# A change to a kernel

A Trainium2 kernel in raw Bass for eight cores. Each change is traced through the code before it is run; then its result is given, and at the end why.

## The inputs

From the reference program:

~~~python
kernel_name = 'mk_seq_postln_d1_jaxref_r8_8a362b'
~~~

The reference program's inputs, by name, type and shape, before any split over the cores:

~~~text
L0_attn_x: float32 [16, 512, 128]
L0_attn_Wq: float32 [128, 128]
L0_attn_bq: float32 [128]
L0_attn_Wk: float32 [128, 128]
L0_attn_bk: float32 [128]
L0_attn_Wv: float32 [128, 128]
L0_attn_bv: float32 [128]
L0_attn_Wo: float32 [128, 128]
L0_attn_bo: float32 [128]
L0_attn_Wks: float32 [128]
L0_attn_bks: float32 []
L0_ffn_gate_w: float32 [8, 128]
L0_ffn_w1: float32 [8, 128, 128]
L0_ffn_w2: float32 [8, 128, 128]
L0_ffn_w3: float32 [8, 128, 128]
L0_ffn_w1s: float32 [1, 128, 128]
L0_ffn_w2s: float32 [1, 128, 128]
L0_ffn_w3s: float32 [1, 128, 128]
~~~

## The kernel

This version passes the check below. Parts that the changes do not touch are left out, as marked.

~~~python
from contextlib import ExitStack
import numpy as np
import concourse.bass as bass
from concourse import mybir
ALU = mybir.AluOpType
ACT = mybir.ActivationFunctionType
F32 = mybir.dt.float32
BF16 = mybir.dt.bfloat16
F32R = mybir.dt.float32r
AX_X = mybir.AxisListType.X
CORES = 8
P = 128
BATCH, T, C = 16, 512, 128
SEQS = BATCH // CORES
HEADS = 16
HS = C // HEADS
KEEP = 64
QB = 64
NBLK = T // QB
NCAND = NBLK - 1
TURNS = SEQS * NBLK
EXPERTS = 8
# ... lines 23 to 28 left out
SCALE = 1.0 / HS ** 0.5
EPS = 1e-5
MASKED = -1e30
KVS = 2 * C + 1
HALVES = 2
SLOTS = HEADS // HALVES
PAIRS = SLOTS // 2
GRP = 4
VW = C + 2 * HS
VRING = 3
KRING = 3
# ... lines 40 to 46 stand in the diff
    r = np.arange(P)[:, None]
    c = np.arange(P)[None, :]
    u = r % QB
    t = {
        "ident": (r == c),
        "before": (r < c),
# ... lines 53 to 58 stand in the diff
        "odd": (r // HS % 2 == np.arange(2)[None, :]),
        "head": (r // HS % SLOTS == np.arange(SLOTS)[None, :]),
    }
    return np.concatenate([np.asarray(t[n], np.float32).reshape(P, w) for n, w in CONST_PARTS], axis=1)
def post_ln_layer(nc, x, x_t, wq_t, bq, w_kvs, b_kvs, wo_t, bo, gate_t, w1, w3, w2, consts, out):
    gate_dram = nc.dram_tensor("gate_dram", (UNITS, EXPERTS, UTOK), F32, kind="Internal").ap()
    with ExitStack() as ctx:
        def sb(name, shape, dt=F32):
            return ctx.enter_context(nc.sbuf_tensor(name, shape, dt))
        def bank(name):
            return ctx.enter_context(nc.psum_tensor(name, [P, 512], F32))
        def sem(name):
            return ctx.enter_context(nc.semaphore(name))
        table = sb("table", [P, sum(w for _, w in CONST_PARTS)])
        at, tables = 0, {}
        for n, w in CONST_PARTS:
            tables[n] = table[:, at:at + w]
            at += w
        ident = tables["ident"]
        ident_bf = sb("ident_bf", [P, P], BF16)
# ... lines 79 to 84 stand in the diff
        wkvs_sb = sb("wkvs_sb", [P, KVS])
        bias_all = sb("bias_all", [P, KVS])
        bias_new = sb("bias_new", [P, KVS])
        wo2 = sb("wo2", [P, 2, C])
        bo_sb = sb("bo_sb", [P, C])
        gate_w = sb("gate_w", [P, EXPERTS])
        w_hi = sb("w_hi", [P, 2, NE, HIDDEN], F32R)
        w_lo = sb("w_lo", [P, 2, NE, HIDDEN], F32R)
# ... lines 93 to 110 stand in the diff
        perm = sb("perm", [P, KEEP])
# ... lines 112 to 118 stand in the diff
        z1 = sb("z1", [P, UNITS, UT, C])
        stats = sb("stats", [P, 2, UT, 6])
        mv = sb("mv", [P, 2, UT, 2])
# ... lines 122 to 126 left out
        x1 = sb("x1", [P, UNITS, UT, C])
# ... lines 128 to 139 left out
        gate_b = [sb("gate_b", [P, EXPERTS, UTOK]),
                  qbd_bf[:].rearrange("p s k j q -> p (s k j q)").bitcast(F32).rearrange("p (e t) -> p e t", e=EXPERTS)]
        n_in = 2 * NE * HIDDEN
        arrivals = gate_b[0][:].rearrange("p e t -> p (e t)")
# ... lines 144 to 150 stand in the diff
        y_sb = xn_sb[:].rearrange("p s t c -> p (s t) c").rearrange("p (u j) c -> p u j c", j=UT)
        bank_a = [bank("bank_a0"), bank("bank_a1")]
        bank_b = [bank("bank_b0"), bank("bank_b1")]
# ... lines 154 to 160 stand in the diff
        gate_out = sem("gate_out")
        gate_in = [sem("gate_in0"), sem("gate_in1")]
        y_out = sem("y_out")
        q_done, kv_done, tp_done, count_done = sem("q_done"), sem("kv_done"), sem("tp_done"), sem("count_done")
        a_done, b_done, o_done, y_done = sem("a_done"), sem("b_done"), sem("o_done"), sem("y_done")
        x1t_done, logit_done, gatet_done = sem("x1t_done"), sem("logit_done"), sem("gatet_done")
# ... lines 167 to 173 stand in the diff
        tables_ready, ones_zeroed = sem("tables_ready"), sem("ones_zeroed")
        qbf_ready, qhi_ready, q_lo_done = sem("qbf_ready"), sem("qhi_ready"), sem("q_lo_done")
        kvs_ready, ties_done, beats_ready = sem("kvs_ready"), sem("ties_done"), sem("beats_ready")
        perm_ready, mask_ready, max_ready = sem("perm_ready"), sem("mask_ready"), sem("max_ready")
        rden_done, attn_ready, z1_ready = sem("rden_done"), sem("attn_ready"), sem("z1_ready")
        stats_done, mv_ready, x1_ready = sem("stats_done"), sem("mv_ready"), sem("x1_ready")
# ... lines 180 to 199 stand in the diff
                eng.wait_ge(s, count)
        def turn_of(i):
            return i % SEQS, i // SEQS
        def cand_of(k):
# ... lines 204 to 211 stand in the diff
            half = TILES // UNITS
            return t // half, half * s + t % half
        def mask_of(s, k):
            return mask0[:] if k == 0 else mask[:, s, k - 1, :]
        def banks_of(n):
            return bank_a if n % 2 == 0 else bank_b
# ... lines 218 to 220 left out
        @block.sync
        def _(sp):
            sp.dma_start(xt_sb[:, 0, :], x_t[0]).then_inc(xt_in[0], 16)
# ... lines 224 to 233 stand in the diff
                sp.wait_ge(gate_out, 16 * u + 16)
                if u == 0:
                    sp.wait_ge(w_lo_ready, len(W_PIECES))
                    sp.wait_ge(wo2_ready, 1)
                else:
                    sp.wait_ge(a_done, HALVES * TURNS)
                for part, e in enumerate((slice(0, GATES_FIRST), slice(GATES_FIRST, EXPERTS))):
                    sp.dma_start(gate_b[u][:, e, :].rearrange("p e t -> p (e t)"),
# ... lines 242 to 244 left out
            for u in range(UNITS):
                sp.wait_ge(y_ready, u + 1)
                for s in range(SEQS):
                    sp.dma_start(out[s].rearrange("(t p) c -> p t c", p=P)[:, half * u:half * (u + 1), :],
                                 y_sb[:, u, half * s:half * (s + 1), :]).then_inc(y_out, 16)
            sp.wait_ge(y_out, 16 * UNITS * SEQS)
        @block.gpsimd
# ... lines 252 to 273 stand in the diff
                pool.tensor_copy(
                    vals[:, s, c % VRING].rearrange("p (r w) -> p r w", w=VW)[:, :, 0:C].rearrange(
                        "p r (g m) -> p r g m", g=GRP)[:, :, :, 0:2 * HS],
                    kvs[:, s, c % 2, C:2 * C].rearrange("p (g r i) -> p r g i", g=GRP, r=2)).then_inc(vals_ready, 1)
            def weigh(i):
                pool.wait_ge(exp_done, HALVES * i + 2)
                e = probs[0:QB, i % 2]
                pool.tensor_tensor(e, e, tables["times"][0:QB, :].unsqueeze(1).to_broadcast([QB, HEADS, QB]),
                                   ALU.mult).then_inc(weighted, 1)
            def inverse_deviation(u, sets, moments_ready, added, ready):
                pool.wait_ge(moments_ready, u + 1)
                pool.tensor_tensor(var[:, sets], mv[:, sets, :, 1], eps[:], ALU.add).then_inc(added, 1)
                pool.wait_ge(added, u + 1)
                pool.tensor_tensor(rstd[:, sets], var[:, sets], minus_half[:], ALU.pow).then_inc(ready, 1)
            def scale_x(n):
# ... lines 289 to 293 left out
                wait(pool, x_lo_ready[n % 2], n // 2)
                pool.tensor_tensor(x_of(n), x1t[:, u, :], gate_b[u][:, ORDER[e], :], ALU.mult).then_inc(xe_ready, 1)
            def lower_x(n):
# ... lines 297 to 322 stand in the diff
                if 0 <= i - W_LO_AT < len(W_PIECES):
                    w, of = W_PIECES[i - W_LO_AT]
                    pool.wait_ge(w_hi_ready, i - W_LO_AT + 1)
                    pool.tensor_tensor(w_lo[:, w, of, :], w_in[:, w, of, :], w_hi[:, w, of, :], ALU.subtract).then_inc(w_lo_ready, 1)
# ... lines 327 to 338 left out
        def _(pe):
            def mm(out_, lhs, rhs, start=True, stop=True):
                return pe.matmul(out_, lhs, rhs, start=start, stop=stop, skip_group_check=True)
            m_read = [q_lo_done, 0]
            def use_bank_m(reader, count_after):
                wait(pe, *m_read)
                m_read[:] = reader, count_after
            def queries(s):
                pe.wait_ge(xt_in[s], 16)
                use_bank_m(q_lo_done, s + 1)
                mm(bank_m[:], wq_sb[:], xt_sb[:, s, :]).then_inc(q_done, 1)
            def project(s, c):
                if c == 1:
                    pe.wait_ge(xt_in[s], 16)
                    mm(bank_kv[s][:, 0:KVS], xt_sb[:, s, 0:P], wkvs_sb[:]).then_inc(kv_done, 1)
                    return
                pe.wait_ge(mask_ready, nth(s, c - 1))
                mm(bank_kv[s][KEEP:P, 0:KVS], xt_sb[:, s, QB * c:QB * (c + 1)], wkvs_sb[:])
                pe.wait_ge(perm_ready, nth(s, c - 1))
                mm(bank_kv[s][0:KEEP, 0:KVS], perm[:], kvs[:, s, (c - 1) % 2, :]).then_inc(kv_done, 1)
# ... lines 359 to 365 stand in the diff
                mm(bank_kv[s][:, 3 * P:4 * P], seen_bf[:], beats[:], stop=False)
                mm(bank_kv[s][:, 3 * P:4 * P], ident_bf[:], future_bf[:], start=False).then_inc(count_done, 1)
# ... lines 368 to 402 stand in the diff
                s, k = turn_of(i)
                c = cand_of(k)
                wait(pe, attn_ready, i)
                pe.wait_ge(vals_ready, nth(s, c))
                pe.wait_ge(exp_done, HALVES * i + 2)
                if k == 0:
                    pe.wait_ge(weighted, s + 1)
                for col in range(2):
                    for r in range(2):
                        for g in range(GRP):
                            rows = slice(32 * g, 32 * g + 32)
                            lhs = ones_pair[:, r, :] if col else vals[:, s, c % VRING, C * r + 32 * g:C * r + 32 * g + 32]
                            h = 4 * g + 2 * r
                            last = mm(bank_o[rows, P * col:P * (col + 1)], lhs,
                                      probs[:, i % 2, h:h + 2, :].rearrange("p h q -> p (h q)"),
                                      start=col == 0 and r == 0, stop=r == 1)
                last.then_inc(o_done, 1)
            def project_out(s, t):
                n = nth_tile(s, t)
                pe.wait_ge(attn_ready, SEQS * (2 * t + 1) + s + 1)
# ... lines 423 to 425 left out
                for h in range(2):
                    last = mm(bank_m[:, 0:C], attn[:, s, h].rearrange("p k q -> p (k q)"), wo2[:, h, :],
                              start=h == 0, stop=h == 1)
                last.then_inc(y_done, 1)
            def turn_x1(u):
                pe.wait_ge(x1_ready, u + 1)
                use_bank_m(x1t_ready, u + 1)
                for t in range(UT):
                    last = pe.transpose(bank_m[:, t * P:(t + 1) * P], x1[:, u, t, :], ident)
                last.then_inc(x1t_done, 1)
            def gate_logits(u):
                use_bank_m(lsub_ready, u + 1)
                for t in range(UT):
                    last = mm(bank_m[:, EXPERTS * t:EXPERTS * (t + 1)], x1t[:, u, t * P:(t + 1) * P], gate_w[:])
                last.then_inc(logit_done, 1)
            def turn_gates(u):
                pe.wait_ge(gate_ready, u + 1)
                use_bank_m(gate_rows_ready, u + 1)
                for t in range(UT):
                    last = pe.transpose(bank_m[0:EXPERTS, t * P:(t + 1) * P], gate[:, t, :], ident)
                last.then_inc(gatet_done, 1)
            def up(n):
                e = ORDER[n % NE]
                if n == 0:
                    pe.wait_ge(max_ready, HALVES * TURNS)
                    pe.wait_ge(w_lo_ready, len(W_PIECES))
                elif n == 1:
                    pe.wait_ge(exp_done, HALVES * TURNS)
# ... lines 454 to 456 left out
                hi, lo = x_hi[:, n % 2, :], x_lo[:, n % 2, :]
                for w, (bank_, done) in enumerate(zip(banks_of(n), (g_done, u_done))):
                    mm(bank_[:], w_hi[:, w, e, :], hi, stop=False)
                    mm(bank_[:], w_hi[:, w, e, :], lo, start=False, stop=False)
                    mm(bank_[:], w_lo[:, w, e, :], hi, start=False).then_inc(done, 1)
            def down(n):
                u, e = n // NE, n % NE
# ... lines 464 to 470 stand in the diff
                if e == NE - 1:
                    last.then_inc(ffn_done, 1)
            pe.wait_ge(wq_in, 16 * N_WQ)
            queries(0)
            pe.wait_ge(wkvs_in, 16)
            for s in range(SEQS):
                project(s, 1)
            pe.wait_ge(table_in, 16)
            turn(0, 1)
            pe.wait_ge(tables_ready, 1)
            for i in range(TURNS + 2):
                s, k = turn_of(i)
                s1, k1 = turn_of(i - 1)
                if 1 <= i and k1 + 2 <= NCAND:
                    turn(s1, k1 + 2)
                if i < TURNS:
                    logits_a(i)
                if i == 0:
                    queries(1)
                if i == 14:
                    turn_gates(0)
                if i < TURNS and k < NCAND:
                    count(s, k + 1)
                if 1 <= i <= TURNS:
# ... lines 495 to 504 stand in the diff
                    turn_x1(0)
                if i == 13:
                    gate_logits(0)
# ... lines 508 to 521 left out
                    turn_gates(1)
        @block.scalar
        def _(act):
# ... lines 525 to 559 stand in the diff
                               bank_b[g][:], ACT.Exp, scale=SCALE).then_inc(exp_done, 1)
            def copy_x1t(u):
                act.wait_ge(x1t_done, u + 1)
                act.wait_ge(kv_done, nth(SEQS - 1, NCAND))
                act.activation(x1t[:, u], bank_m[:], ACT.Copy).then_inc(x1t_ready, 1)
# ... lines 565 to 567 left out
            def copy_gates(u):
                act.wait_ge(gatet_done, u + 1)
                wait(act, gate_out, 16 * u)
# ... lines 571 to 577 stand in the diff
                else:
                    act.wait_ge(x1t_ready, n // NE + 1)
                act.activation(x_hi[:, n % 2, :], x_of(n), ACT.Copy).then_inc(x_hi_ready, 1)
            def tanh(n):
                act.wait_ge(g_done, n + 1)
                if n < 2:
# ... lines 584 to 605 stand in the diff
                    w, of = W_PIECES[i - W_HI_AT]
                    act.wait_ge(weights_in, 16 * N_WEIGHTS)
                    act.activation(w_hi[:, w, of, :], w_in[:, w, of, :], ACT.Copy).then_inc(w_hi_ready, 1)
# ... lines 609 to 623 left out
                    copy_gates(1)
        @block.vector
# ... lines 626 to 631 stand in the diff
            dve.wait_ge(table_in, 16)
            dve.tensor_copy(ident_bf[:], ident)
# ... lines 634 to 655 stand in the diff
                own = kvs[:, s, c % 2, 2 * C:KVS]
# ... lines 657 to 686 stand in the diff
                dve.reciprocal(rden[:].rearrange("p h q -> p (h q)"), bank_o[:, P:2 * P]).then_inc(rden_done, 1)
                dve.wait_ge(rden_done, i + 1)
                if k >= 2 and k % 2 == 0:
                    dve.wait_ge(y_done, nth_tile(s, k // 2 - 1))
                dve.tensor_tensor(attn[:, s, :, k % 2, :], bank_o[:, 0:P].rearrange("p (h q) -> p h q", h=2), rden[:],
                                  ALU.mult).then_inc(attn_ready, 1)
            def residual(s, t):
# ... lines 694 to 698 left out
                dve.tensor_tensor(z1[:, u, j, :], bank_m[:, 0:C], xn_sb[:, s, t, :], ALU.add).then_inc(z1_ready, 1)
            def moments(u, sets, z, summed, ready):
# ... lines 701 to 703 left out
                for t in range(UT):
                    last = dve.bn_aggr(mv[:, sets, t, :], stats[:, sets, t, :])
                last.then_inc(ready, 1)
# ... lines 707 to 709 left out
            def norm1(u):
                dve.wait_ge(rstd_ready, u + 1)
                for t in range(UT):
                    last = dve.tensor_scalar(x1[:, u, t, :], z1[:, u, t, :], mv[:, 0, t, 0:1], rstd[:, 0, t:t + 1],
                                             ALU.subtract, ALU.mult)
                last.then_inc(x1_ready, 1)
            def norm2_moments(u):
                dve.wait_ge(ffn_done, u + 1)
                dve.tensor_tensor(z2[:, u], bank_kv[u][:].rearrange("p (t c) -> p t c", c=C), x1[:, u], ALU.add).then_inc(z2_ready, 1)
                dve.wait_ge(z2_ready, u + 1)
                moments(u, 1, z2[:, u], stats2_done, mv2_ready)
            def norm2(u):
                dve.wait_ge(rstd2_ready, u + 1)
                for t in range(UT):
                    last = dve.tensor_scalar(y_sb[:, u, t, :], z2[:, u, t, :], mv[:, 1, t, 0:1], rstd[:, 1, t:t + 1],
                                             ALU.subtract, ALU.mult)
                last.then_inc(y_ready, 1)
# ... lines 727 to 729 left out
            def gates_shift(u):
                logits = bank_m[:, 0:UT * EXPERTS].rearrange("p (t e) -> p t e", e=EXPERTS)
                dve.wait_ge(logit_done, u + 1)
                dve.tensor_reduce(lmax[:], logits, AX_X, ALU.max).then_inc(gate_step, 1)
                dve.wait_ge(gate_step, GATE_STEPS * u + 1)
                dve.tensor_tensor(lsub[:], logits, lmax[:].unsqueeze(2).to_broadcast(over_e),
                                  ALU.subtract).then_inc(lsub_ready, 1)
# ... lines 737 to 741 left out
            def gates_softmax(u):
# ... lines 743 to 745 left out
                gate_chain(u, dve.tensor_tensor(score[:], lexp[:], linv[:].unsqueeze(2).to_broadcast(over_e), ALU.mult), 4)
                other, own = pairs_of_scores()
                gate_chain(u, dve.tensor_tensor(equal[:], other, own, ALU.is_equal), 5)
                ee = equal[:].rearrange("p t e f -> p t (e f)")
                gate_chain(u, dve.tensor_tensor(ee, ee, tables["lower8"].unsqueeze(1).to_broadcast(
                    [P, UT, EXPERTS ** 2]), ALU.mult), 6)
            def gates_choose(u):
                other, own = pairs_of_scores()
                gate_chain(u, dve.tensor_tensor(better[:], other, own, ALU.is_gt), 7)
                gate_chain(u, dve.tensor_tensor(better[:], better[:], equal[:], ALU.add), 8)
                gate_chain(u, dve.tensor_reduce(rank8[:], better[:], AX_X, ALU.add), 9)
# ... lines 757 to 764 stand in the diff
                gated = tanh_g[:, n % 2]
                bank_of_g, bank_of_u = banks_of(n)
                dve.scalar_tensor_tensor(gated, gated, 1.0, bank_of_g[:], ALU.add, ALU.mult).then_inc(gated_done, 1)
                dve.wait_ge(u_done, n + 1)
                dve.wait_ge(gated_done, n + 1)
                dve.scalar_tensor_tensor(hid[:, n % 2, :], gated, 0.5, bank_of_u[:], ALU.mult, ALU.mult).then_inc(hid_ready, 1)
# ... lines 771 to 808 stand in the diff
                    last.then_inc(wo2_ready, 1)
                if i == 11:
# ... lines 811 to 819 left out
            normalise(TURNS - 1)
# ... lines 821 to 863 left out
    for core in range(CORES):
# ... lines 865 to 872 left out
~~~

## The check

Each version is built for the chip and then run in the instruction-level simulator with its race detector on. The run must end, and the outputs must be finite and agree with the reference within bounds. A version can fail by a data race, a semaphore race, a deadlock, NaN or inf, wrong values, a read of memory that it has not written, or a refusal by the build. The simulator fills memory that was never written with NaN and refuses most reads of bytes that still belong to an earlier tile.

## Change 1, to the kernel above

~~~diff
--- before.py
+++ after.py
@@ -40,7 +40,8 @@
 SHARED = EXPERTS
 ORDER = [SHARED] + list(range(EXPERTS))
 N_UP = UNITS * NE
-CONST_PARTS = [("ident", P), ("before", P), ("seen", P), ("future", P), ("future0", P),
+BIG = -MASKED
+CONST_PARTS = [("ident", P), ("before", P), ("seen", P), ("future", P), ("future0", P), ("minus_same", P),
                ("slot", KEEP), ("times", QB), ("lower8", EXPERTS * EXPERTS), ("head", SLOTS),
                ("odd", 2)]
 def shape_constants():
@@ -53,6 +54,7 @@
         "seen": (r < KEEP) | (r - KEEP <= c % QB),
         "future": KEEP * (c - KEEP > u),
         "future0": (c > u),
+        "minus_same": -1 * (u == c % QB),
         "slot": np.broadcast_to(P - 1 - np.arange(KEEP), (P, KEEP)),
         "times": np.where(np.arange(QB)[None, :] == r, KEEP - np.arange(QB)[None, :], 1),
         "lower8": np.broadcast_to(np.tril(np.ones((EXPERTS, EXPERTS)), -1).reshape(1, -1), (P, EXPERTS ** 2)),
@@ -79,6 +81,8 @@
         negid_bf = sb("negid_bf", [P, P], BF16)
         seen_bf = sb("seen_bf", [P, P], BF16)
         future_bf = sb("future_bf", [P, P], BF16)
+        minus_same_bf = sb("minus_same_bf", [P, P], BF16)
+        too_many = sb("too_many", [P, 1])
         ones_pair = sb("ones_pair", [P, 2, 32])
         wq_sb = sb("wq_sb", [P, C])
         bq_sb = sb("bq_sb", [P, 1])
@@ -93,18 +97,15 @@
         w2_sb = sb("w2_sb", [P, NE, C])
         xt_sb = sb("xt_sb", [P, SEQS, T])
         xn_sb = sb("xn_sb", [P, SEQS, TILES, C])
-        q_hi = sb("q_hi", [P, SEQS, T], F32R)
-        q_lo = sb("q_lo", [P, SEQS, T], F32R)
+        q_hl = sb("q_hl", [P, SEQS, NBLK, 2, QB], F32R)
         q_bf = sb("q_bf", [P, SEQS, T], BF16)
-        qbd_hi = sb("qbd_hi", [P, SEQS, NBLK, SLOTS, QB], F32R)
-        qbd_lo = sb("qbd_lo", [P, SEQS, NBLK, SLOTS, QB], F32R)
+        qbd_hl = sb("qbd_hl", [P, SEQS, NBLK, 2, SLOTS, QB], F32R)
         qbd_bf = sb("qbd_bf", [P, SEQS, NBLK, SLOTS, QB], BF16)
         kvs = sb("kvs", [P, SEQS, 2, KVS])
         vals = sb("vals", [P, SEQS, VRING, 2 * VW])
-        kt = sb("kt", [P, HALVES, P])
-        kt_hi = sb("kt_hi", [P, SEQS, KRING, HALVES, P], F32R)
-        kt_lo = sb("kt_lo", [P, SEQS, KRING, HALVES, P], F32R)
-        kt_bf = sb("kt_bf", [P, SEQS, KRING, HALVES, P], BF16)
+        kt_hi = sb("kt_hi", [P, SEQS, KRING, P], F32R)
+        kt_lo = sb("kt_lo", [P, SEQS, KRING, P], F32R)
+        kt_bf = sb("kt_bf", [P, SEQS, KRING, P], BF16)
         ties = sb("ties", [P, P])
         beats = sb("beats", [P, P], BF16)
         wins = sb("wins", [P, 1])
@@ -112,7 +113,7 @@
         mask0 = sb("mask0", [P, P], BF16)
         mask = sb("mask", [P, SEQS, NCAND, P], BF16)
         rowmax = sb("rowmax", [P, 2, HALVES, PAIRS])
-        maxmask = sb("maxmask", [P, HALVES, PAIRS, P], BF16)
+        maxmask = sb("maxmask", [P, 2, HALVES, PAIRS, P], BF16)
         probs = sb("probs", [P, 2, HEADS, QB])
         rden = sb("rden", [P, 2, QB])
         attn = sb("attn", [P, SEQS, 2, 2, QB])
@@ -144,7 +145,8 @@
         w_in = arrivals[:, 0:n_in].rearrange("p (w e h) -> p w e h", w=2, e=NE)
         wo_in = arrivals[:, n_in:n_in + C]
         xe = sb("xe", [P, 2, UTOK])
-        x_hi, x_lo = q_hi, q_lo
+        halves_of_x = q_hl[:].rearrange("p s k v q -> p s (k v q)").rearrange("p s (w t) -> p s w t", w=2)
+        x_hi, x_lo = halves_of_x[:, :, 0, :], halves_of_x[:, :, 1, :]
         tanh_g = probs[:, 0].rearrange("p h q -> p (h q)").rearrange("p (b t) -> p b t", t=UTOK)
         hid = probs[:, 1].rearrange("p h q -> p (h q)").rearrange("p (b t) -> p b t", t=UTOK)
         z2 = z1
@@ -154,7 +156,8 @@
         bank_kv = [bank("bank_kv0"), bank("bank_kv1")]
         bank_o = bank("bank_o")
         bank_m = bank("bank_m")
-        wq_in, wkvs_in, bias_in = sem("wq_in"), sem("wkvs_in"), sem("bias_in")
+        wq_in, wkvs_in, bias_in, late_bias_in = sem("wq_in"), sem("wkvs_in"), sem("bias_in"), sem("late_bias_in")
+        spread_bf_in, spread_hl_in = [sem("spread_bf_in0"), sem("spread_bf_in1")], [sem("spread_hl_in0"), sem("spread_hl_in1")]
         table_in, weights_in = sem("table_in"), sem("weights_in")
         xt_in = [sem(f"xt_in{s}") for s in range(SEQS)]
         xn_in = sem("xn_in")
@@ -167,7 +170,7 @@
         g_done, u_done, ffn_done = sem("g_done"), sem("u_done"), sem("ffn_done")
         q_ready, kt_ready, exp_done = sem("q_ready"), sem("kt_ready"), sem("exp_done")
         qlo_ready, maxmask_ready = sem("qlo_ready"), sem("maxmask_ready")
-        dve_maxmask_ready = sem("dve_maxmask_ready")
+        qbd_zeroed = sem("qbd_zeroed")
         x1t_ready, lexp_ready, gate_rows_ready = sem("x1t_ready"), sem("lexp_ready"), sem("gate_rows_ready")
         tanh_done, x_hi_ready, w_hi_ready = sem("tanh_done"), sem("x_hi_ready"), sem("w_hi_ready")
         wo2_ready = sem("wo2_ready")
@@ -180,20 +183,20 @@
         gate_step, lsub_ready, gate_ready = sem("gate_step"), sem("lsub_ready"), sem("gate_ready")
         gated_done, hid_ready, x_lo_ready = sem("gated_done"), sem("hid_ready"), [sem("x_lo_ready0"), sem("x_lo_ready1")]
         z2_ready, stats2_done, mv2_ready, y_ready = sem("z2_ready"), sem("stats2_done"), sem("mv2_ready"), sem("y_ready")
-        half_set, vals_zeroed, kt_zeroed = sem("half_set"), sem("vals_zeroed"), sem("kt_zeroed")
-        kt_lo_ready, vals_ready = sem("kt_lo_ready"), sem("vals_ready")
+        half_set, vals_zeroed = sem("half_set"), sem("vals_zeroed")
+        kt_lo_ready, kt_hi_ready, vals_ready = sem("kt_lo_ready"), sem("kt_hi_ready"), sem("vals_ready")
         weighted, res_ready, w_lo_ready = sem("weighted"), sem("res_ready"), sem("w_lo_ready")
         var_done, rstd_ready = sem("var_done"), sem("rstd_ready")
         var2_done, rstd2_ready, xe_ready = sem("var2_done"), sem("rstd2_ready"), sem("xe_ready")
-        N_WQ, N_WEIGHTS = 2, 7
+        N_WQ, N_WEIGHTS = 2, 5
         GATES_FIRST = 2
         HALF_ROWS = [slice(P // HALVES * g, P // HALVES * (g + 1)) for g in range(HALVES)]
-        ACT_PAIRS = [PAIRS, PAIRS - 2]
         FIRST = 2
-        N_SPREADS = SEQS * (NBLK - FIRST + 1)
+        SPREAD = 16 * HEADS
+        ZEROING = 3
         W_PIECE = NE // 3
         W_PIECES = [(w, slice(e, e + W_PIECE)) for w in range(2) for e in range(0, NE, W_PIECE)]
-        W_HI_AT, W_LO_AT = 4, 5
+        W_HI_AT, W_LO_AT = 7, 8
         BY_POOL = (6,)
         def wait(eng, s, count):
             if count > 0:
@@ -204,8 +207,8 @@
             return max(k, 1)
         def nth(s, c):
             return SEQS * (c - 1) + s + 1
-        def nth_spread(s, k):
-            return SEQS * max(k - FIRST + 1, 0) + s + 1
+        def head_rows(h):
+            return slice(HS * h, HS * (h + 1))
         def nth_tile(s, t):
             return SEQS * t + s + 1
         def place(s, t):
@@ -224,10 +227,22 @@
             sp.dma_start(wkvs_sb[:], w_kvs).then_inc(wkvs_in, 16)
             sp.dma_start(table[:], consts).then_inc(table_in, 16)
             sp.dma_start(xt_sb[:, 1, :], x_t[1]).then_inc(xt_in[1], 16)
-            for dst, src in [(w_in[:, 0], w1), (w_in[:, 1], w3), (w2_sb[:], w2), (wo_in, wo_t), (gate_w[:], gate_t)]:
-                sp.dma_start(dst, src).then_inc(weights_in, 16)
             for s in range(SEQS):
                 sp.dma_start(xn_sb[:, s], x[s].rearrange("(t p) c -> p t c", p=P)).then_inc(xn_in, 16)
+            sp.wait_ge(qbd_zeroed, ZEROING)
+            for s in range(SEQS):
+                sp.wait_ge(q_ready, s + 1)
+                for h in range(HEADS):
+                    sp.dma_start(qbd_bf[head_rows(h), s, FIRST:NBLK, h % SLOTS, :],
+                                 q_bf[head_rows(h), s, FIRST * QB:T].rearrange("p (k q) -> p k q", q=QB)
+                                 ).then_inc(spread_bf_in[s], 16)
+                sp.wait_ge(q_lo_done, s + 1)
+                for h in range(HEADS):
+                    sp.dma_start(qbd_hl[head_rows(h), s, FIRST:NBLK, :, h % SLOTS, :].rearrange("p k v q -> p (k v) q").bitcast(F32),
+                                 q_hl[head_rows(h), s, FIRST:NBLK].rearrange("p k v q -> p (k v) q").bitcast(F32)
+                                 ).then_inc(spread_hl_in[s], 16)
+            for dst, src in [(wo_in, wo_t), (gate_w[:], gate_t), (w_in[:, 0], w1), (w_in[:, 1], w3), (w2_sb[:], w2)]:
+                sp.dma_start(dst, src).then_inc(weights_in, 16)
             for u in range(UNITS):
                 sp.wait_ge(gate_rows_ready, u + 1)
                 sp.dma_start(gate_dram[u], gate_rows[:]).then_inc(gate_out, 16)
@@ -252,22 +267,30 @@
         def _(pool):
             pool.memset(minus_half[:], -0.5).then_inc(half_set, 1)
             pool.memset(eps[:], EPS).then_inc(half_set, 1)
-            pool.memset(kt_bf[:], 0.0).then_inc(kt_zeroed, 1)
-            pool.memset(kt_hi[:].bitcast(F32), 0.0).then_inc(kt_zeroed, 1)
-            pool.memset(kt[:], 0.0).then_inc(kt_zeroed, 1)
+            pool.memset(too_many[:], -(KEEP - 0.5) * BIG).then_inc(half_set, 1)
             pool.memset(vals[:], 0.0).then_inc(vals_zeroed, 1)
-            pool.wait_ge(half_set, 2)
+            pool.memset(qbd_hl[:, 0, FIRST:NBLK].bitcast(F32), 0.0).then_inc(qbd_zeroed, 1)
+            pool.memset(qbd_hl[:, 1, FIRST:NBLK - 3].bitcast(F32), 0.0).then_inc(qbd_zeroed, 1)
+            pool.wait_ge(half_set, 3)
             pool.wait_ge(vals_zeroed, 1)
-            pool.wait_ge(kt_zeroed, 3)
-            def spread(src, dst, s, blocks, done):
-                shape = [P, blocks.stop - blocks.start, SLOTS, QB]
+            def spread_lo(s):
+                shape = [P, FIRST, SLOTS, QB]
                 pool.tensor_tensor(
-                    dst[:, s, blocks],
-                    src[:, s].rearrange("p (k q) -> p k q", q=QB)[:, blocks].unsqueeze(2).to_broadcast(shape),
-                    tables["head"].unsqueeze(1).unsqueeze(3).to_broadcast(shape), ALU.mult).then_inc(done, 1)
-            def split_keys(s, c):
-                pool.wait_ge(kt_ready, nth(s, c))
-                pool.tensor_tensor(kt_lo[:, s, c % KRING], kt[:], kt_hi[:, s, c % KRING], ALU.subtract).then_inc(kt_lo_ready, 1)
+                    qbd_hl[:, s, 0:FIRST, 1], q_hl[:, s, 0:FIRST, 1].unsqueeze(2).to_broadcast(shape),
+                    tables["head"].unsqueeze(1).unsqueeze(3).to_broadcast(shape), ALU.mult).then_inc(qlo_ready, 1)
+            def chosen(s, c):
+                pool.wait_ge(beats_ready, nth(s, c))
+                wait(pool, kv_done, nth(s, c) - 1 if c > 1 else s)
+                pool.tensor_scalar(perm[:], tables["slot"], wins[:], None, ALU.is_equal).then_inc(perm_ready, 1)
+            def max_less_mask(i):
+                s, k = turn_of(i)
+                if k > 0:
+                    pool.wait_ge(mask_ready, nth(s, k))
+                for g in range(HALVES):
+                    pool.wait_ge(max_ready, HALVES * i + g + 1)
+                    wait(pool, b_done, HALVES * (i - 2) + g + 1 if i > 1 else 0)
+                    pool.tensor_tensor(maxmask[:, i % 2, g], rowmax[:, i % 2, g].unsqueeze(2).to_broadcast([P, PAIRS, P]),
+                                       mask_of(s, k).unsqueeze(1).to_broadcast([P, PAIRS, P]), ALU.add).then_inc(maxmask_ready, 1)
             def spread_values(s, c):
                 pool.wait_ge(kvs_ready, nth(s, c))
                 wait(pool, o_done, SEQS * (c - VRING) + s + 1 if c > VRING else 0)
@@ -297,26 +320,25 @@
                 pool.wait_ge(x_hi_ready, n + 1)
                 pool.tensor_tensor(x_lo[:, n % 2, :], x_of(n), x_hi[:, n % 2, :], ALU.subtract).then_inc(x_lo_ready[n % 2], 1)
             pool.wait_ge(table_in, 16)
-            for s in range(SEQS):
+            def begin(s):
                 pool.wait_ge(q_lo_done, s + 1)
-                spread(q_lo, qbd_lo, s, slice(0, FIRST), qlo_ready)
-                split_keys(s, 1)
+                spread_lo(s)
                 spread_values(s, 1)
+            begin(0)
             for i in range(TURNS + 2):
                 s, k = turn_of(i)
+                if i < TURNS and k < NCAND:
+                    chosen(s, k + 1)
+                if i == 1:
+                    begin(1)
+                if 1 <= i and turn_of(i - 1)[1] + 2 <= NCAND:
+                    spread_values(turn_of(i - 1)[0], turn_of(i - 1)[1] + 2)
                 if i in (1, 2):
                     weigh(i - 1)
-                if 1 <= i and turn_of(i - 1)[1] + 2 <= NCAND:
-                    s1, k1 = turn_of(i - 1)
-                    split_keys(s1, k1 + 2)
-                    spread_values(s1, k1 + 2)
-                if i < TURNS and k + FIRST < NBLK:
-                    blocks = slice(k + FIRST, k + FIRST + 1)
-                    pool.wait_ge(qbf_ready, nth_spread(SEQS - 1, 0))
-                    spread(q_bf, qbd_bf, s, blocks, qbf_ready)
-                    spread(q_lo, qbd_lo, s, blocks, qlo_ready)
+                if i < TURNS:
+                    max_less_mask(i)
                 if i in (3, 4):
-                    pool.wait_ge(weights_in, 16 * N_WEIGHTS)
+                    pool.wait_ge(late_bias_in, 32)
                     pool.wait_ge(xn_in, 16 * SEQS)
                     pool.tensor_tensor(xn_sb[:, i - 3], xn_sb[:, i - 3], bo_sb[:].unsqueeze(1).to_broadcast([P, TILES, C]),
                                        ALU.add).then_inc(res_ready, 1)
@@ -359,7 +381,7 @@
             def turn(s, c):
                 pe.wait_ge(kvs_ready, nth(s, c))
                 pe.transpose(bank_kv[s][:, 3 * P:4 * P], kvs[:, s, c % 2, 2 * C:KVS].to_broadcast([P, P]), ident)
-                use_bank_m(kt_ready, nth(s, c))
+                use_bank_m(kt_lo_ready, nth(s, c))
                 pe.transpose(bank_m[:, 0:P], kvs[:, s, c % 2, 0:C], ident).then_inc(tp_done, 1)
             def count(s, c):
                 pe.wait_ge(beats_ready, nth(s, c))
@@ -368,35 +390,47 @@
             def logits_a(i):
                 s, k = turn_of(i)
                 c = cand_of(k)
-                pe.wait_ge(qbf_ready, nth_spread(s, k))
+                if k < FIRST:
+                    pe.wait_ge(qbf_ready, s + 1)
+                else:
+                    pe.wait_ge(spread_bf_in[s], SPREAD)
                 pe.wait_ge(kt_ready, nth(s, c))
                 if k > 0:
                     pe.wait_ge(mask_ready, nth(s, k))
                 for g in range(HALVES):
                     wait(pe, max_ready, HALVES * (i - 1) + g + 1 if i else 0)
-                    mm(bank_a[g][:], ident_bf[:], mask_of(s, k).unsqueeze(1).to_broadcast([P, PAIRS, P]), stop=False)
-                    for p in range(PAIRS):
+                    rows = HALF_ROWS[g]
+                    mm(bank_a[g][:], minus_same_bf[rows, :], mask_of(s, k)[rows, :].unsqueeze(1).to_broadcast([P // HALVES, PAIRS, P]),
+                       stop=False)
+                for p in range(PAIRS):
+                    for g in range(HALVES):
+                        rows = HALF_ROWS[g]
                         last = mm(bank_a[g][:, p * P:(p + 1) * P],
-                                  qbd_bf[:, s, k, 2 * p:2 * p + 2, :].rearrange("p h q -> p (h q)"),
-                                  kt_bf[:, s, c % KRING, g], start=False, stop=p == PAIRS - 1)
-                    last.then_inc(a_done, 1)
+                                  qbd_bf[rows, s, k, 2 * p:2 * p + 2, :].rearrange("p h q -> p (h q)"),
+                                  kt_bf[rows, s, c % KRING, :], start=False, stop=p == PAIRS - 1)
+                        if p == PAIRS - 1:
+                            last.then_inc(a_done, 1)
             def logits_b(i):
                 s, k = turn_of(i)
                 c = cand_of(k)
-                pe.wait_ge(qhi_ready, nth_spread(s, k))
-                pe.wait_ge(qlo_ready, nth_spread(s, k))
+                if k < FIRST:
+                    pe.wait_ge(qhi_ready, s + 1)
+                    pe.wait_ge(qlo_ready, s + 1)
+                else:
+                    pe.wait_ge(spread_hl_in[s], SPREAD)
                 pe.wait_ge(kt_lo_ready, nth(s, c))
+                for n, (k_, v) in enumerate(((kt_hi, 0), (kt_hi, 1), (kt_lo, 0))):
+                    for g in range(HALVES):
+                        if n == 0:
+                            wait(pe, exp_done, HALVES * (i - 1) + g + 1 if i else 0)
+                        rows = HALF_ROWS[g]
+                        mm(bank_b[g][:], k_[rows, s, c % KRING, :], qbd_hl[rows, s, k, v].rearrange("p h q -> p (h q)"),
+                           start=n == 0, stop=False)
                 for g in range(HALVES):
-                    wait(pe, exp_done, HALVES * (i - 1) + g + 1 if i else 0)
-                    for n, (k_, q_) in enumerate(((kt_hi, qbd_hi), (kt_hi, qbd_lo), (kt_lo, qbd_hi))):
-                        mm(bank_b[g][:], k_[:, s, c % KRING, g], q_[:, s, k].rearrange("p h q -> p (h q)"),
-                           start=n == 0, stop=False)
                     pe.wait_ge(maxmask_ready, HALVES * i + g + 1)
-                    if g == 1:
-                        pe.wait_ge(dve_maxmask_ready, i + 1)
                     for p in range(PAIRS):
                         last = mm(bank_b[g][:, p * P:(p + 1) * P],
-                                  maxmask[:, g, p], negid_bf[:],
+                                  maxmask[:, i % 2, g, p], negid_bf[:],
                                   start=False, stop=p == PAIRS - 1)
                     last.then_inc(b_done, 1)
             def values(i):
@@ -464,7 +498,7 @@
                 pe.wait_ge(hid_ready, n + 1)
                 if e == 0:
                     pe.wait_ge(mask_ready, nth(SEQS - 1, NCAND))
-                    pe.wait_ge(kt_ready, nth(SEQS - 1, NCAND))
+                    pe.wait_ge(kt_lo_ready, nth(SEQS - 1, NCAND))
                 for t in range(UT):
                     last = mm(bank_kv[u][:, t * C:(t + 1) * C], hid[:, n % 2, t * P:(t + 1) * P], w2_sb[:, ORDER[e], :],
                               start=e == 0 and t == 0, stop=e == NE - 1)
@@ -495,10 +529,10 @@
                     logits_b(i - 1)
                 if i >= 4 and turn_of(i - 4)[1] % 2 == 1:
                     project_out(turn_of(i - 4)[0], turn_of(i - 4)[1] // 2)
+                if i == 0:
+                    turn(1, 1)
                 if i < TURNS and k + 2 <= NCAND:
                     project(s, k + 2)
-                if i == 0:
-                    turn(1, 1)
                 if i >= TURNS:
                     up(i - TURNS)
                 if i == 12:
@@ -525,35 +559,26 @@
             act.dma_start(wq_sb[:], wq_t).then_inc(wq_in, 16)
             act.dma_start(bq_sb[:], bq).then_inc(wq_in, 16)
             act.dma_start(bias_all[:], b_kvs.to_broadcast([P, KVS])).then_inc(bias_in, 16)
-            act.dma_start(bias_new[KEEP:P, :], b_kvs.to_broadcast([P - KEEP, KVS])).then_inc(weights_in, 16)
-            act.dma_start(bo_sb[:], bo.to_broadcast([P, C])).then_inc(weights_in, 16)
-            act.wait_ge(half_set, 2)
+            act.dma_start(bias_new[KEEP:P, :], b_kvs.to_broadcast([P - KEEP, KVS])).then_inc(late_bias_in, 16)
+            act.dma_start(bo_sb[:], bo.to_broadcast([P, C])).then_inc(late_bias_in, 16)
+            act.wait_ge(half_set, 3)
             act.activation(warm[:], eps[:], ACT.Exp)
             act.wait_ge(wq_in, 16 * N_WQ)
             def queries(s):
                 act.wait_ge(q_done, s + 1)
                 act.activation(q_bf[:, s], bank_m[:], ACT.Identity, bias=bq_sb[:])
-                act.activation(q_hi[:, s], bank_m[:], ACT.Identity, bias=bq_sb[:]).then_inc(q_ready, 1)
+                act.activation(q_hl[:, s, :, 0, :], bank_m[:].rearrange("p (k q) -> p k q", q=QB), ACT.Identity,
+                               bias=bq_sb[:]).then_inc(q_ready, 1)
             def keys(s, c):
                 act.wait_ge(tp_done, nth(s, c))
-                wait(act, kt_lo_ready, nth(s, c) - 1)
                 if c > KRING:
                     act.wait_ge(b_done, HALVES * (SEQS * (c - KRING) + s + 1))
-                if (s, c) == (0, 1):
-                    act.wait_ge(kt_zeroed, 3)
-                for g, rows in enumerate(HALF_ROWS):
-                    act.activation(kt_bf[rows, s, c % KRING, g], bank_m[rows, 0:P], ACT.Copy)
-                    act.activation(kt_hi[rows, s, c % KRING, g], bank_m[rows, 0:P], ACT.Copy)
-                    last = act.activation(kt[rows, g], bank_m[rows, 0:P], ACT.Copy)
-                last.then_inc(kt_ready, 1)
-            def max_less_mask(i, g):
-                s, k = turn_of(i)
-                act.wait_ge(max_ready, HALVES * i + g + 1)
-                wait(act, b_done, HALVES * (i - 1) + g + 1 if i else 0)
-                for p in range(ACT_PAIRS[g]):
-                    last = act.activation(maxmask[:, g, p], mask_of(s, k), ACT.Identity,
-                                          bias=rowmax[:, i % 2, g, p:p + 1], scale=-1.0)
-                last.then_inc(maxmask_ready, 1)
+                act.activation(kt_hi[:, s, c % KRING, :], bank_m[:, 0:P], ACT.Copy).then_inc(kt_hi_ready, 1)
+                act.activation(kt_bf[:, s, c % KRING, :], bank_m[:, 0:P], ACT.Copy).then_inc(kt_ready, 1)
+            def masks(s, c):
+                act.wait_ge(count_done, nth(s, c))
+                act.activation(mask[:, s, c - 1, :], bank_kv[s][:, 3 * P:4 * P], ACT.Relu, bias=too_many[:],
+                               scale=BIG).then_inc(mask_ready, 1)
             def exps(i, g):
                 act.wait_ge(b_done, HALVES * i + g + 1)
                 act.activation(probs[:, i % 2, SLOTS * g:SLOTS * (g + 1)].rearrange("p h q -> p (h q)"),
@@ -571,7 +596,10 @@
                 act.activation(gate_rows[:], bank_m[0:EXPERTS, :], ACT.Copy).then_inc(gate_rows_ready, 1)
             def upper_x(n):
                 if n < 2:
-                    act.wait_ge(qhi_ready, N_SPREADS)
+                    act.wait_ge(qhi_ready, SEQS)
+                    act.wait_ge(qlo_ready, SEQS)
+                    act.wait_ge(spread_hl_in[n], SPREAD)
+                    act.wait_ge(b_done, HALVES * SEQS * FIRST)
                 wait(act, u_done, n - 1)
                 if n % NE:
                     act.wait_ge(xe_ready, n - n // NE)
@@ -584,22 +612,23 @@
                     act.wait_ge(o_done, TURNS - 1)
                 wait(act, hid_ready, n - 1)
                 act.activation(tanh_g[:, n % 2], banks_of(n)[0][:], ACT.Tanh, scale=0.5).then_inc(tanh_done, 1)
-            for s in range(SEQS):
-                queries(s)
-                keys(s, 1)
+            queries(0)
+            keys(0, 1)
+            queries(1)
             for i in range(TURNS + 1):
                 if 1 <= i and turn_of(i - 1)[1] + 2 <= NCAND:
                     keys(turn_of(i - 1)[0], turn_of(i - 1)[1] + 2)
                 if i == 14:
                     copy_gates(0)
+                if i < TURNS and turn_of(i)[1] < NCAND:
+                    masks(turn_of(i)[0], turn_of(i)[1] + 1)
+                if i == 0:
+                    keys(1, 1)
                 for g in range(HALVES):
                     if i >= 1:
                         exps(i - 1, g)
                 if i == 13:
                     exp_gates(0)
-                for g in range(HALVES):
-                    if i < TURNS:
-                        max_less_mask(i, g)
                 if i == 12:
                     copy_x1t(0)
                 if 0 <= i - W_HI_AT < len(W_PIECES):
@@ -626,6 +655,8 @@
         def _(dve):
             dve.memset(ones_pair[:], 0.0).then_inc(ones_zeroed, 1)
             dve.memset(bias_new[0:KEEP, :], 0.0)
+            dve.memset(qbd_bf[:, :, FIRST:NBLK].rearrange("p s k h q -> p s (k h q)").bitcast(F32), 0.0)
+            dve.memset(qbd_hl[:, 1, NBLK - 3:NBLK].bitcast(F32), 0.0).then_inc(qbd_zeroed, 1)
             dve.wait_ge(ones_zeroed, 1)
             for r in range(2):
                 dve.memset(ones_pair[:, r, 2 * HS * r:2 * HS * (r + 1)], 1.0)
@@ -634,22 +665,32 @@
             dve.tensor_scalar(negid_bf[:], ident, -1.0, None, ALU.mult)
             dve.tensor_copy(seen_bf[:], tables["seen"])
             dve.tensor_copy(future_bf[:], tables["future"])
-            dve.tensor_scalar(mask0[:], tables["future0"], MASKED, None, ALU.mult).then_inc(tables_ready, 1)
-            def spread(src, dst, s, blocks, done):
-                from_ = src[:, s].rearrange("p (k q) -> p k q", q=QB)[:, blocks]
-                shape = [P, blocks.stop - blocks.start, SLOTS, QB]
-                dve.tensor_tensor(dst[:, s, blocks], from_.unsqueeze(2).to_broadcast(shape),
+            dve.tensor_copy(minus_same_bf[:], tables["minus_same"])
+            dve.tensor_scalar(mask0[:], tables["future0"], BIG, None, ALU.mult).then_inc(tables_ready, 1)
+            def spread(from_, to, done):
+                shape = [P, FIRST, SLOTS, QB]
+                dve.tensor_tensor(to, from_.unsqueeze(2).to_broadcast(shape),
                                   tables["head"].unsqueeze(1).unsqueeze(3).to_broadcast(shape), ALU.mult).then_inc(done, 1)
+            def spread_bf(s):
+                spread(q_bf[:, s, 0:FIRST * QB].rearrange("p (k q) -> p k q", q=QB), qbd_bf[:, s, 0:FIRST], qbf_ready)
+            def spread_hi(s):
+                spread(q_hl[:, s, 0:FIRST, 0], qbd_hl[:, s, 0:FIRST, 0], qhi_ready)
             def split_q(s):
                 dve.wait_ge(q_ready, s + 1)
-                dve.scalar_tensor_tensor(q_lo[:, s], bank_m[:], bq_sb[:], q_hi[:, s], ALU.add, ALU.subtract).then_inc(q_lo_done, 1)
+                dve.scalar_tensor_tensor(q_hl[:, s, :, 1, :], bank_m[:].rearrange("p (k q) -> p k q", q=QB), bq_sb[:],
+                                         q_hl[:, s, :, 0, :], ALU.add, ALU.subtract).then_inc(q_lo_done, 1)
+            def split_keys(s, c):
+                dve.wait_ge(kt_hi_ready, nth(s, c))
+                dve.wait_ge(kt_ready, nth(s, c))
+                dve.tensor_tensor(kt_lo[:, s, c % KRING, :], bank_m[:, 0:P], kt_hi[:, s, c % KRING, :],
+                                  ALU.subtract).then_inc(kt_lo_ready, 1)
             def candidates(s, c):
                 dve.wait_ge(kv_done, nth(s, c))
                 if c > 2:
                     dve.wait_ge(vals_ready, nth(s, c - 2))
                 bias = bias_all if c == 1 else bias_new
                 if c == 2 and s == 0:
-                    dve.wait_ge(weights_in, 16 * N_WEIGHTS)
+                    dve.wait_ge(late_bias_in, 32)
                 dve.tensor_tensor(kvs[:, s, c % 2, :], bank_kv[s][:, 0:KVS], bias[:], ALU.add).then_inc(kvs_ready, 1)
             def ranks(s, c):
                 dve.wait_ge(tp_done, nth(s, c))
@@ -657,30 +698,16 @@
                 others = bank_kv[s][:, 3 * P:4 * P]
                 dve.scalar_tensor_tensor(ties[:], others, own, tables["before"], ALU.is_equal, ALU.mult).then_inc(ties_done, 1)
                 dve.wait_ge(ties_done, nth(s, c))
+                wait(dve, count_done, nth(s, c) - 1)
+                wait(dve, perm_ready, min(nth(s, c) - 1, SEQS * (NCAND - 1)))
                 dve.scalar_tensor_tensor(beats[:], others, own, ties[:], ALU.is_lt, ALU.add,
                                          accum_out=wins[:]).then_inc(beats_ready, 1)
-                if c < NCAND:
-                    dve.wait_ge(beats_ready, nth(s, c))
-                    dve.tensor_scalar(perm[:], tables["slot"], wins[:], None, ALU.is_equal).then_inc(perm_ready, 1)
-            def masks(s, c):
-                dve.wait_ge(count_done, nth(s, c))
-                dve.tensor_scalar(mask[:, s, c - 1, :], bank_kv[s][:, 3 * P:4 * P], KEEP - 0.5, MASKED,
-                                  ALU.is_ge, ALU.mult).then_inc(mask_ready, 1)
             def maxima(i):
                 wait(dve, maxmask_ready, HALVES * (i - 1))
-                wait(dve, dve_maxmask_ready, i - 1)
                 for g in range(HALVES):
                     dve.wait_ge(a_done, HALVES * i + g + 1)
                     dve.tensor_reduce(rowmax[:, i % 2, g], bank_a[g][:].rearrange("p (a j) -> p a j", a=PAIRS),
                                       AX_X, ALU.max).then_inc(max_ready, 1)
-            def max_less_mask(i):
-                s, k = turn_of(i)
-                dve.wait_ge(max_ready, HALVES * (i + 1))
-                wait(dve, b_done, HALVES * i)
-                for p in range(ACT_PAIRS[1], PAIRS):
-                    last = dve.tensor_scalar(maxmask[:, 1, p], mask_of(s, k), -1.0, rowmax[:, i % 2, 1, p:p + 1],
-                                              ALU.mult, ALU.add)
-                last.then_inc(dve_maxmask_ready, 1)
             def normalise(i):
                 s, k = turn_of(i)
                 dve.wait_ge(o_done, i + 1)
@@ -757,8 +784,6 @@
                 dve.scalar_tensor_tensor(gate[:], rank8[:], 1.5, score[:], ALU.is_lt, ALU.mult).then_inc(gate_ready, 1)
             def lower_x(n):
                 dve.wait_ge(x_hi_ready, n + 1)
-                if n < 2:
-                    dve.wait_ge(qlo_ready, N_SPREADS)
                 dve.tensor_tensor(x_lo[:, n % 2, :], x_of(n), x_hi[:, n % 2, :], ALU.subtract).then_inc(x_lo_ready[n % 2], 1)
             def hidden(n):
                 dve.wait_ge(tanh_done, n + 1)
@@ -771,38 +796,36 @@
             dve.wait_ge(bias_in, 16)
             candidates(0, 1)
             split_q(0)
-            spread(q_bf, qbd_bf, 0, slice(0, FIRST), qbf_ready)
+            spread_bf(0)
+            split_keys(0, 1)
             candidates(1, 1)
-            spread(q_hi, qbd_hi, 0, slice(0, FIRST), qhi_ready)
+            spread_hi(0)
             for i in range(TURNS + 2):
                 s, k = turn_of(i)
                 if i < TURNS and k < NCAND:
                     ranks(s, k + 1)
-                if i < TURNS:
-                    maxima(i)
-                if i < TURNS and k < NCAND:
-                    masks(s, k + 1)
-                if i == 12:
-                    norm1(0)
-                if i == 13:
-                    gates_shift(0)
+                if 1 <= i and turn_of(i - 1)[1] + 2 <= NCAND:
+                    split_keys(turn_of(i - 1)[0], turn_of(i - 1)[1] + 2)
                 if i > TURNS:
                     lower_x(2)
                 if i >= 3:
                     normalise(i - 3)
                 if i < TURNS:
-                    max_less_mask(i)
+                    maxima(i)
+                if i == 12:
+                    norm1(0)
+                if i == 13:
+                    gates_shift(0)
+                if i == 0:
+                    split_q(1)
+                    spread_bf(1)
+                    split_keys(1, 1)
+                    spread_hi(1)
                 if i < TURNS and k + 2 <= NCAND:
                     candidates(s, k + 2)
                 if i >= 4 and turn_of(i - 4)[1] % 2 == 1:
                     residual(turn_of(i - 4)[0], turn_of(i - 4)[1] // 2)
-                if i == 0:
-                    split_q(1)
-                    spread(q_bf, qbd_bf, 1, slice(0, FIRST), qbf_ready)
-                    spread(q_hi, qbd_hi, 1, slice(0, FIRST), qhi_ready)
-                if i < TURNS and k + FIRST < NBLK:
-                    spread(q_hi, qbd_hi, s, slice(k + FIRST, k + FIRST + 1), qhi_ready)
-                if i == 4:
+                if i == 5:
                     dve.wait_ge(weights_in, 16 * N_WEIGHTS)
                     for h in range(2):
                         last = dve.tensor_scalar(wo2[:, h, :], wo_in, tables["odd"][:, h:h + 1], None, ALU.mult)
~~~

### Trace

1. Hunks in order.
 - Constants: `BIG`, a `minus_same` table, and SBUF tiles `minus_same_bf` and `too_many`.
 - Buffers: `q_hi`/`q_lo` become `q_hl`, `qbd_hi`/`qbd_lo` become `qbd_hl`. The kt tiles lose HALVES, `kt` goes, `maxmask` doubles, and `x_hi`/`x_lo` alias `q_hl`.
 - Semaphores: `late_bias_in`, `spread_bf_in`, `spread_hl_in`, `qbd_zeroed` and `kt_hi_ready` are new; `N_WEIGHTS` is 5.
 - SP: per-head spread DMAs; weights load later.
 - Pool: zeroing, `spread_lo`, `chosen` (writes `perm`), and all of `maxmask`.
 - PE: 64-row matmuls in `logits_a` and `logits_b`; `use_bank_m(kt_lo_ready)`; `turn(1, 1)` moves.
 - ACT: `keys`, and `masks` by Relu. DVE: zeroing, `split_keys`, reordered loop.

2. Space. `kt` frees 1024 bytes per partition, `kt_hi` and `kt_lo` 3072 each, `kt_bf` 1536. `maxmask` adds 2048, the tables about 770. The total shrinks.

3. Is the mask algebra right with 64 rows? For half g, `minus_same_bf[rows, :]` gives out[c,j] = -mask[64g + c%64, j]. Mask rows 0-63 must equal rows 64-127: `seen` depends on c % QB as the stationary operand, and `future` and `future0` depend on u = r % QB. They are equal. Relu(BIG*count - 63.5*BIG) is 0 for count ≤ 63 and at least 0.5e30 from 64 on, finite in bf16. `maxmask` is rowmax + mask, negated by `negid_bf`: the old meaning.

4. Do the 64-row matmuls collide? Half 0 writes `bank_a[0]`, half 1 `bank_a[1]`. The Trainium skill's PSUM page says that different row tiles must not write one bank at the same time; here each row tile keeps its own bank. In `bank_b[g]` the following `maxmask` matmuls use all 128 rows and so include that half's rows. Key rows 64g..64g+63 hold heads 8g..8g+7, matching `h % SLOTS` in `qbd_hl`.

5. Zeroing and spreads. Pool clears seq 0 blocks 2-7 and seq 1 blocks 2-4. DVE clears seq 1 blocks 5-7 and, earlier in its FIFO, all of `qbd_bf` blocks 2-7. SP waits for all 3 increments. The hl DMA merges k (step 1024) and v (step 512), a legal merge, leaving three dims. Both sides are bitcast to F32, so no cast is asked of the SP queue. It waits `q_ready` and `q_lo_done`. Each semaphore receives 16 × 16 = 256 and is waited for only at `SPREAD` = 256, so partial counts satisfy nothing. `late_bias_in` at 32 and `weights_in` at 80 are full totals too.

6. Bank_m. ACT reads for `kt_hi` and `kt_bf`; `split_keys` waits both semaphores before DVE reads, and PE waits `kt_lo_ready`. No two engines overlap there. ACT's mask read of `bank_kv[s]` follows `count_done`, and `project` waits `mask_ready` before rewriting the bank.

7. Startup. PE: queries(0), projects, turn(0,1), logits_a(0), queries(1) (needs `kt_lo_ready` 1), count(0,1), turn(1,1), project(0,2). DVE reaches `split_keys(0, 1)` before the loop. ACT masks(0,1) follows count, then keys(1,1) follows turn(1,1), freeing DVE's `split_keys(1, 1)`. Pool supplies perm 1 at i=0. No cycle. In a middle trip, i=5, ranks(1,3) needs `perm_ready` 5, posted by Pool at i=4; logits_b(4) needs Pool's `max_less_mask(4)`.

8. Rings. `maxmask[i % 2]` waits b_done for i-2; `rowmax` waits `maxmask_ready` 2(i-1). `keys` for c=4 waits b_done 2(3+s), past the k=1 turn. `upper_x` waits `qhi_ready`, `qlo_ready` and `spread_hl_in[n]`, covering DVE, Pool and DMA reads of `q_hl`; `x_lo` follows `x_hi_ready`.

9. Is `perm` overwritten too soon? `chosen` index n waits only kv_done n-1, while perm n-1 is consumed by project n+1. `beats_ready` n comes from ranks n at DVE i=n-1, after `candidates` at i=n-2 waited kv_done n+1. For n=3 that is kv_done 4; for n=13, kv_done 14. Closed by DVE order.

10. Is `wins` overwritten too soon? ranks n writes `accum_out=wins[:]` after `min(nth(s, c) - 1, SEQS * (NCAND - 1))`, a cap of 12. `chosen` runs for k < NCAND, so c=7 is included: index 13 is read at Pool i=12. ranks(1,7), n=14, waits only `perm_ready` 12, one short. Other waits: `count_done` 13 depends on beats, not on Pool's read; `tp_done` 14 and maxima(12)'s `maxmask_ready` 22 do not order it.

11. One further chain exists. At i=12 DVE runs `norm1(0)`, which waits `rstd_ready` from Pool's `inverse_deviation`, before ranks(1,7). If Pool issues that call in its trip 12, it stands behind chosen(0,7), the first item of the trip, so the read is ordered at least by Pool's program order. If it is issued in trip 11, nothing printed orders the read with the write. `moments` for unit 0 can finish only after residual(1,1) at DVE i=11, so both placements are possible. The call is in left-out lines and is not guessed.

12. Late pieces. `w_hi` runs at ACT i=7..12 and `w_lo` at Pool i=8..13, before up(0) at i=16. wo2 moves to i=5, before project_out at i=6. SP's gate load still waits `w_lo_ready` and `wo2_ready` before overwriting `gate_b[0]`.

13. Weighing. Values, space, banks, startup and counts close. The riskiest new access is Pool's read of `wins` for (0,7): its own cap is one short, and only `dve.wait_ge(rstd_ready, u + 1)` in `norm1` can close it, by a placement not printed. No printed line establishes a failure, so a narrow pass is forecast, with a data race as the alternative.

Verdict before the run: it passes the check (chance of passing: 56 in 100).

### Result

The version failed with a data race.

~~~text
RaceCondition: Single-core race (core 0)
WRITE(wins) without proper synchronization with prior op READ(wins) which is Pool instruction #73, but this WRITE is only synchronized with Pool instructions through #72.
Prior Instruction I-337 :  PL TensorScalarPtr wait:S[kv_done]>=12 out=[dt.float32@perm_set:[[64, 128], [1, 64]]] in=[dt.float32@table_set+768:[[970, 128], [1, 64]], dt.float32@wins_set:[[1, 128], [1, 1]]] op0=AluOpType.is_equal reverse0=False op1=AluOpType.bypass reverse1=False apply_transpose=False is_tensor_scalar_addr=False is_scalar_tensor_tensor=False is_tensor_tensor_scan=False negate_second_output=False  update:S[perm_ready]++1
Current Instruction I-2376 : DVE TensorScalarPtr wait:S[perm_ready]>=12 out=[dt.bfloat16@beats_set:[[128, 128], [1, 128]], dt.float32@wins_set:[[1, 128], [1, 1]]] in=[dt.float32@bank_kv1_set+384:[[512, 128], [1, 128]], dt.float32@kvs_set+1027:[[1028, 128], [1, 1]], dt.float32@ties_set:[[128, 128], [1, 128]]] op0=AluOpType.is_lt reverse0=False op1=AluOpType.add reverse1=False apply_transpose=False is_tensor_scalar_addr=False is_scalar_tensor_tensor=True is_tensor_tensor_scan=False negate_second_output=False  update:S[beats_ready]++1
~~~

## Trying a fix

Step 10 found this fault. Pool #73 is its index-13 read of `wins` in `chosen(0, 7)`; DVE's I-2376 is `ranks(1, 7)`, waiting `perm_ready` 12. The run refutes step 11's hoped-for order. The wait must reach 13; elsewhere it already equals `nth(s, c) - 1`.

~~~diff
--- before.py
+++ after.py
@@ -700,5 +700,5 @@
                 dve.wait_ge(ties_done, nth(s, c))
                 wait(dve, count_done, nth(s, c) - 1)
-                wait(dve, perm_ready, min(nth(s, c) - 1, SEQS * (NCAND - 1)))
+                wait(dve, perm_ready, nth(s, c) - 1)
                 dve.scalar_tensor_tensor(beats[:], others, own, ties[:], ALU.is_lt, ALU.add,
                                          accum_out=wins[:]).then_inc(beats_ready, 1)
~~~

Only `ranks(1, 7)` changes, from 12 to 13. Pool posts 13 at the head of trip 12, after `beats_ready` 13 and `kv_done` 12, both available by then, so no cycle appears. The fourteenth increment needs `beats_ready` 14 and so follows the wait. No space is added. The remaining risk is a second fault hidden later, in the expert phase whose buffers and left-out lines meet the new layout. Chance of passing: 80 in 100.

The patched version passed the check.

The run confirms that a wait for 13 before `ranks(1, 7)` closes the race and brings no deadlock; it was not run on a chip. The patch cures the fault for the check and gives up nothing of the change except that DVE may no longer pass Pool's `chosen(0, 7)`. Another place to mend is the `chosen` loop: its bound `k < NCAND` still builds two `perm` values that no `project` consumes.

## Why change 1 failed

The rule comes from the message: a write must be ordered after the other engine's earlier read of the same bytes. Before the change DVE built `perm` itself under `if c < NCAND`, so reading and rewriting `wins` stayed on one queue, where the next call's wait for `ties_done` ordered the two. By the code `project` stops at c = 7 and waits at most `perm_ready` 12, so the overlap could spoil only dead values of `perm` (not run).

On a chip. Only the checker objects to this; by the code and the pages no harm to the result on a chip follows (not run).

The trace in hindsight. Step 10 found the exact pair and counts. Step 11 rightly left the order open; step 13 gave the finding away: "No printed line establishes a failure, so a narrow pass is forecast." An accidental order through `rstd_ready` was allowed to outweigh a wait that is visibly one short.

The "through #72" of the message refutes that order; `inverse_deviation` was likely issued in trip 11, though its line is not printed.

The printed code showed the imbalance without it: 14 increments of `perm_ready` against a cap of 12, and no `project` that uses `perm` of c = 7. Two lines disagreed, the loop bound and the cap, and agreement could be restored at either; the patched version does it at the cap. The trace never observed that the extra `chosen` calls are dead.

To carry over. When a step moves to another engine, compare how often the loop issues it with the cap in the waits that protect its operands, the last index included. A wait one short is a race unless some other edge orders the two accesses. Where that edge would depend on a line that is not shown, do not count on it.
